# A change to a kernel

A Trainium2 kernel in raw Bass. Each change is traced through the code before it is run; then its result is given, and at the end why.

## The inputs

The reference program's inputs, by name, type and shape:

~~~text
x: float32 [12500, 16]
src: int32 [400000]
dst: int32 [400000]
edge_attr_8: float32 [400000, 8]
node_vec1: float32 [12500, 1]
L0_gnn_W1: float32 [16, 96]
L0_gnn_a_src1: float32 [3, 32]
L0_gnn_a_dst1: float32 [3, 32]
L0_gnn_b1: float32 [96]
L0_gnn_W2: float32 [96, 32]
L0_gnn_a_src2: float32 [1, 32]
L0_gnn_a_dst2: float32 [1, 32]
L0_gnn_b2: float32 [32]
L0_gnn_Wf: float32 [32, 16]
L0_gnn_bf: float32 [16]
L1_gnn_W1: float32 [16, 32]
L1_gnn_b1: float32 [32]
L1_gnn_gamma: float32 [32]
L1_gnn_beta: float32 [32]
L1_gnn_W2: float32 [32, 16]
L1_gnn_b2: float32 [16]
L2_gnn_W1: float32 [64, 32]
L2_gnn_b1: float32 [64]
L2_gnn_W2: float32 [16, 64]
L2_gnn_b2: float32 [16]
L3_gnn_W_msg_tp: float32 [16, 8, 16]
L3_gnn_W_msg_lin: float32 [16, 16]
L3_gnn_W_upd_tp: float32 [16, 16, 16]
L3_gnn_W_upd_lin: float32 [16, 16]
~~~

## The kernel

This version passes the check below. Parts that the changes do not touch are left out, as marked.

~~~python
import numpy as np
import concourse.bass as bass
from concourse import mybir
from contextlib import ExitStack
F32 = mybir.dt.float32
BF16 = mybir.dt.bfloat16
F16 = mybir.dt.float16
I32 = mybir.dt.int32
ALU = mybir.AluOpType
ACT = mybir.ActivationFunctionType
AX = mybir.AxisListType
P = 128
N, E = 12500, 400000
LANE = E // P
CH = 125
NCH = LANE // CH
PAIRS = NCH // 2
GRP = 5
NG = CH // GRP
DG = 4
DC = DG * GRP
SG = NG - DG
SC = SG * GRP
LS = NCH * SC
NT = 100
NP = NT * P
# ... lines 27 to 30 left out
PC = 40
PARTS, PART_T = 2, mybir.dt.float32r
NB = PC // BE
PCH = CH - PC
# ... lines 35 to 44 left out
        self.eng, self.sem, self.n, self.base, self.starts = eng, sem, 0, [], []
# ... lines 46 to 60 left out
def over_chunks(eng, body, chain=None, per=0):
    with eng.Fori(0, PAIRS) as j:
        if chain:
            chain.enter(j, 2 * per)
        body(2 * j, 0, j)
        body(2 * j + 1, 1, j)
        if chain:
            chain.leave(PAIRS, 2 * per)
    body(NCH - 1, 0, PAIRS)
# ... lines 70 to 75 left out
class Ctx:
    def __init__(self, nc, stack):
        self.nc, self.stack, self.count = nc, stack, 0
# ... lines 79 to 82 left out
    def sem(self, name):
        sem = self.stack.enter_context(self.nc.semaphore(name))
        self.stack.callback(self.nc.sync.sem_clear, sem)
        return sem
    def pool_dma_sem(self, name):
        sem = self.stack.enter_context(self.nc.semaphore(name))
# ... lines 89 to 91 left out
    def dram(self, name, shape, dt=F32):
        return self.nc.dram_tensor(name, shape, dt).ap()
def scope(k):
    return Ctx(k.nc, k.stack.enter_context(ExitStack()))
def node_linear(k, name, src, w, out, K, M):
    groups = NT // GRP
    with ExitStack() as st:
        c = Ctx(k.nc, st)
        stage = [c.sb(f"{name}_stage{b}", [P, GRP, K]) for b in range(2)]
# ... lines 101 to 103 left out
        staged, transposed, copied, product, evacuated = (
# ... lines 105 to 126 left out
            def _(a):
                def copy(n, b):
                    a.wait_ge(transposed, n + 1)
                    a.activation(tT[b][:, :], pT[b][:, 0:GRP * P], ACT.Copy).then_inc(copied, 1)
                with a.Fori(0, groups // 2) as j:
                    copy(2 * j, 0)
                    copy(2 * j + 1, 1)
# ... lines 134 to 172 left out
            def _(v):
                ch = Chain(v, step)
                ch(v.tensor_reduce(mean[:, :], x[:, :, :], axis=AX.X, op=ALU.add))
                ch(v.tensor_scalar(mean[:, :], mean[:, :], 1.0 / D, None, ALU.mult))
                ch(v.tensor_tensor(x[:, :, :], x[:, :, :], bc(mean[:, :], [P, NT, D], 2), ALU.subtract))
                ch(v.tensor_tensor(sq[:, :, :], x[:, :, :], x[:, :, :], ALU.mult))
                ch(v.tensor_reduce(var[:, :], sq[:, :, :], axis=AX.X, op=ALU.add))
                v.tensor_scalar(var[:, :], var[:, :], 1.0 / D, 1e-5, ALU.mult, ALU.add).then_inc(var_ready, 1)
                v.wait_ge(sd_ready, 1)
                ch(v.reciprocal(var[:, :], sd[:, :]))
                ch(v.tensor_tensor(out[:, :, :], x[:, :, :], bc(var[:, :], [P, NT, D], 2), ALU.mult))
            @block.scalar
            def _(a):
                a.wait_ge(var_ready, 1)
                a.activation(sd[:, :], var[:, :], ACT.Sqrt).then_inc(sd_ready, 1)
# ... lines 188 to 194 left out
            def _(v):
                ch = Chain(v, step)
                ch(v.tensor_tensor(x[:, :, :], x[:, :, :], bc(bias, shape, 1), ALU.add))
                v.tensor_scalar(tmp[:, :, :], x[:, :, :], 0.0, None, ALU.min).then_inc(neg, 1)
                ch(v.tensor_scalar(x[:, :, :], x[:, :, :], 0.0, SELU_SCALE, ALU.max, ALU.mult))
                v.wait_ge(exps, 1)
                ch(v.tensor_scalar(tmp[:, :, :], tmp[:, :, :], 1.0, SELU_ALPHA * SELU_SCALE,
                                   ALU.subtract, ALU.mult))
                ch(v.tensor_tensor(x[:, :, :], x[:, :, :], tmp[:, :, :], ALU.add))
            @block.scalar
            def _(a):
                a.wait_ge(neg, 1)
                a.activation(tmp[:, :, :], tmp[:, :, :], ACT.Exp).then_inc(exps, 1)
def store_nodes(k, name, parts, table):
    with ExitStack() as st:
        c = Ctx(k.nc, st)
        stored = c.sem(name + "_stored")
        with k.nc.Block() as block:
            @block.sync
            def _(s):
                at = 0
                view = table[0:NP, :].rearrange("(t p) f -> p t f", p=P)
                for part in parts:
                    w = part.shape[2]
                    s.dma_start(view[:, :, at:at + w], part).then_inc(stored, 16)
                    at += w
                s.wait_ge(stored, 16 * len(parts))
# ... lines 222 to 226 left out
            def _(v):
                body(v, Chain(v, step))
def lane_carries(k, name, last, F, order, op, scans):
    with ExitStack() as st:
# ... lines 231 to 237 left out
        got, sent = c.pool_dma_sem(name + "_got"), c.pool_dma_sem(name + "_sent")
        buf, table = k.lanes[0:P, 0:F], k.carried[0:P + 1, 0:F]
        scanned = 2 if op == ALU.add else 3
        with k.nc.Block() as block:
# ... lines 242 to 255 left out
            def _(g):
                g.indirect_dma_start(out=ends[:, :], out_offset=None, in_=scans[0:E, :],
                                     in_offset=bass.IndirectOffsetOnAxis(ap=order["mend_from"][:, 0:1], axis=0)
                                     ).then_inc(got, 16)
                g.wait_ge(step, scanned + 1)
                g.indirect_dma_start(out=scans, in_=ends[:, :], in_offset=None,
                                     out_offset=bass.IndirectOffsetOnAxis(ap=order["mend_to"][:, 0:1], axis=0)
                                     ).then_inc(sent, 16)
                g.wait_ge(sent, 16)
            @block.sync
            def _(s):
                with k.nc.allow_non_contiguous_dma("transpose of a small tile"):
                    s.dma_start(buf, last).then_inc(out_sem, 16)
                    s.wait_ge(out_sem, 16)
                    s.dma_start(T[:, :], buf.rearrange("p f -> f p")).then_inc(in_sem, 16)
                    s.dma_start(whole[:, :], order["whole_row"].to_broadcast([F, P])).then_inc(in_sem, 16)
                    s.wait_ge(step, scanned)
                    s.dma_start(table[0:P, :].rearrange("p f -> f p"), T[:, :]).then_inc(shifted, 16)
                    s.wait_ge(shifted, 16)
                    s.dma_start(carried[1:P, :], table[0:P - 1, :]).then_inc(back, 16)
def mend_tables(k, name, order, first_id):
    tab = k.dram(name + "_tab", [NP, 3])
    with ExitStack() as st:
# ... lines 279 to 281 left out
        to = c.sb(name + "_to", [P, 1])
# ... lines 283 to 289 left out
        got, step = c.pool_dma_sem(name + "_got"), c.sem(name + "_step")
        with k.nc.Block() as block:
            @block.gpsimd
            def _(g):
                g.indirect_dma_start(out=row[:, :], out_offset=None, in_=tab,
                                     in_offset=bass.IndirectOffsetOnAxis(ap=first_id[:, 0:1], axis=0)
                                     ).then_inc(got, 16)
            @block.vector
            def _(v):
                ch = Chain(v, step)
                v.wait_ge(got, 16)
                ch(v.tensor_copy(order["mend_from"][:, :], row[:, 0:1]))
                ch(v.tensor_tensor(row[:, 1:2], row[:, 1:2], k.part[:, :], ALU.is_equal))
                ch(v.tensor_tensor(row[:, 1:2], row[:, 1:2], row[:, 2:3], ALU.mult))
                ch(v.tensor_scalar(spare[:, :], k.part[:, :], float(E), None, ALU.add))
                ch(v.tensor_tensor(to[:, :], row[:, 0:1], spare[:, :], ALU.subtract))
                ch(v.tensor_tensor(to[:, :], to[:, :], row[:, 1:2], ALU.mult))
                ch(v.tensor_tensor(to[:, :], to[:, :], spare[:, :], ALU.add))
                ch(v.tensor_copy(order["mend_to"][:, :], to[:, :]))
def extract(k, name, scans, order, out, F, op):
    with ExitStack() as st:
# ... lines 311 to 313 left out
        staged, joined = ([c.sem(f"{name}_{s}{b}") for b in range(2)] for s in ("staged", "joined"))
        got = [c.pool_dma_sem(f"{name}_got{b}") for b in range(2)]
        shape = [P, XT, F]
        with k.nc.Block() as block:
            @block.gpsimd
            def _(g):
                def step(i, b, j):
                    g.wait_ge(joined[b], j + 1)
                    g.tensor_copy(si[b][:, :], order["end"][:, cols(i, XT)]).then_inc(staged[b], 1)
                    g.wait_ge(staged[b], j + 1)
                    g.nop(nofuse=True)
                    for t in range(XT):
                        g.indirect_dma_start(out=gs[b][:, t, :], out_offset=None, in_=scans[0:E, :],
                                             in_offset=bass.IndirectOffsetOnAxis(ap=si[b][:, t:t + 1], axis=0)
                                             ).then_inc(got[b], 16)
# ... lines 329 to 332 left out
            def _(v):
                for b in range(2):
                    v.sem_inc(joined[b], 1)
                def step(i, b, j):
                    v.wait_ge(got[b], (j + 1) * (16 * XT))
# ... lines 338 to 346 left out
def spread(k, name, values, F, table, first):
    view = table_view(k, F, E + NP)
    with ExitStack() as st:
# ... lines 350 to 352 left out
        staged = c.sem(name + "_staged")
        sent, got = c.pool_dma_sem(name + "_sent"), c.pool_dma_sem(name + "_got")
        with k.nc.Block() as block:
            @block.gpsimd
            def _(g):
                with g.Fori(0, NT // XT) as i:
                    g.tensor_copy(si[:, :], k.by_dst["begin"][:, cols(i, XT)]).then_inc(staged, 1)
                    g.tensor_copy(sv[:, :, :], values[:, cols(i, XT), :]).then_inc(staged, 1)
                    g.wait_ge(staged, 2 * i + 2)
                    g.nop(nofuse=True)
                    for t in range(XT):
                        g.indirect_dma_start(out=view, in_=sv[:, t, :], in_offset=None,
                                             out_offset=bass.IndirectOffsetOnAxis(ap=si[:, t:t + 1], axis=0)
                                             ).then_inc(sent, 16)
                    g.wait_ge(sent, (i + 1) * (16 * XT))
                    g.nop(nofuse=True)
                g.indirect_dma_start(out=first, out_offset=None, in_=table,
                                     in_offset=bass.IndirectOffsetOnAxis(ap=k.first_dst[:, 0:1], axis=0)
                                     ).then_inc(got, 16)
# ... lines 372 to 381 stand in the diff
            g.sem_inc(begun, 1)
# ... lines 383 to 410 stand in the diff
        t = Ctx(k.nc, st)
        iota_i = t.sb("iota_i", [P, P], I32)
        part_i = t.sb("part_i", [P, 1], I32)
        part_one = t.sb("part_one", [P, P])
        lane_first = t.sb("lane_first", [P, 1], I32)
        loaded, made, step, whole_out = (t.sem(s) for s in ("su_loaded", "su_made", "su_step", "su_whole"))
        xclear = t.sem("su_xclear")
        with k.nc.Block() as block:
            @block.sync
            def _(s):
                s.dma_start(c.dst_i[:, :], dst.rearrange("(p c) -> p c", p=P)).then_inc(loaded, 16)
                s.dma_start(c.src_i[:, :], src.rearrange("(p c) -> p c", p=P)).then_inc(loaded, 16)
                s.wait_ge(xclear, 2)
                with k.nc.allow_non_contiguous_dma("one value of each lane"):
                    s.dma_start(lane_first[1:P, :],
                                dst.rearrange("(p c) -> p c", p=P)[0:P - 1, LANE - 1:LANE]).then_inc(loaded, 16)
# ... lines 427 to 435 left out
            def _(g):
                g.iota(iota_i[:, :], pattern=[[1, P]], base=0, channel_multiplier=0).then_inc(step, 1)
                g.iota(part_i[:, :], pattern=[[0, 1]], base=0, channel_multiplier=1).then_inc(step, 1)
            @block.vector
            def _(v):
# ... lines 441 to 460 left out
                v.tensor_reduce(c.whole[:, :], c.keep_d[:, :], axis=AX.X, op=ALU.min).then_inc(made, 1)
# ... lines 462 to 494 left out
            def _(pe):
                pe.matmul(pt[:, 0:NT], k.before[:, :], counts[:, :], start=True, stop=True)
                pe.matmul(pt[:, NT:2 * NT], k.ones[:, :], counts[:, :], start=True, stop=True).then_inc(summed, 1)
            @block.gpsimd
            def _(g):
                g.iota(idx[:, :], pattern=[[P, NT]], base=E, channel_multiplier=1).then_inc(iotad, 1)
# ... lines 501 to 545 left out
def scan_chunk(v, ch, data, keep, carry, F, op=ALU.mult, op1=ALU.add, at=0):
# ... lines 547 to 553 left out
    return steps, max(n for _, n, _ in steps)
def histograms(k, c, name):
# ... lines 556 to 562 left out
    cleared, ready, used, counted, zero_made, zeroed = (
# ... lines 564 to 575 left out
    def vector(v, ch, i, q, b, landed):
        start, n, _ = steps[q]
        v.wait_ge(used, i * len(steps) + q + 1)
        for first in range(0, n, GRP):
# ... lines 580 to 583 left out
            for o, (lo, hi) in enumerate(digits_of):
                v.tensor_tensor(oh_lo[o][b][:, part, :], bc(lo[:, at], [P, m, P], 2),
                                bc(k.iota[:, :], [P, m, P], 1), ALU.is_equal).then_inc(ready, 1)
                v.tensor_tensor(oh_hi[o][b][:, part, :], bc(hi[:, at], [P, m, NT], 2),
                                bc(k.iota[:, 0:NT], [P, m, NT], 1), ALU.is_equal).then_inc(ready, 1)
    def vector_last(v):
        v.wait_ge(used, NCH * len(steps) + 2)
# ... lines 591 to 598 left out
    def tensor(pe, i, q, b):
        start, n, direct = steps[q]
        pe.wait_ge(ready, i * made[-1] + made[q])
# ... lines 602 to 629 left out
def gat_gather(k, name, table, F, heads, edges, maxes, carry, side):
    FX = F - heads
    with ExitStack() as st:
        c = Ctx(k.nc, st)
        G = [c.sb(f"{name}_G{b}", [P, CH, F]) for b in range(2)]
        S = [c.sb(f"{name}_S{b}", [P, CH, heads]) for b in range(2)]
        stage = [c.sb(f"{name}_stage{b}", [P, CH], I32) for b in range(2)]
        neg = c.sb(name + "_neg", [P, CH])
        side = side(k, c, name + "h")
        staged = [c.sem(f"{name}_staged{b}") for b in range(2)]
        got = [c.pool_dma_sem(f"{name}_got{b}") for b in range(2)]
        stored = [c.sem(f"{name}_stored{b}") for b in range(2)]
        scanned, step = c.sem(name + "_scanned"), c.sem(name + "_step")
        begun = c.sem(name + "_begun")
# ... lines 644 to 659 stand in the diff
                ch(v.memset(carry[:, 0:heads], -BIG))
                side.vector_first(v)
                def chunk(i, b, j):
                    side.vector_chunk(v, ch, i, b, lambda n: v.wait_ge(begun, i * NG + n // GRP + 1))
                    v.wait_ge(stored[b], (j + 1) * 32)
                    ch(v.tensor_scalar(neg[:, :], k.keep_d[:, cols(i)], 1.0, BIG, ALU.subtract, ALU.mult))
                    v.wait_ge(got[b], (j + 1) * (16 * CH))
                    for h in range(heads):
                        ch.loose(v.tensor_tensor_scan(S[b][:, :, h], neg[:, :], G[b][:, :, FX + h],
# ... lines 669 to 672 left out
                over_chunks(v, chunk, ch, 1 + heads + side.chained)
                side.vector_last(v)
            @block.tensor
            def _(pe):
                side.tensor_first(pe)
                over_chunks(pe, lambda i, b, j: side.tensor_chunk(pe, i, b))
            @block.scalar
            def _(a):
                side.scalar(a)
            @block.sync
# ... lines 683 to 694 stand in the diff
    FX = F - heads
    FO = heads * FX + heads
    with ExitStack() as st:
        c = Ctx(k.nc, st)
        G = [c.sb(f"{name}_G{b}", [P, CH, F]) for b in range(2)]
# ... lines 700 to 704 left out
        stored = [c.sem(f"{name}_stored{b}") for b in range(2)]
        scanned, step, logits, probs = (c.sem(name + s) for s in ("_scanned", "_step", "_logits", "_probs"))
        with k.nc.Block() as block:
            @block.sync
            def _(s):
                for b in range(2):
                    s.sem_inc(stored[b], 16)
                def load(i, b):
                    s.dma_start(G[b][:, :, :],
# ... lines 714 to 716 left out
                def chunk(i, b, j, more):
                    s.wait_ge(scanned, i + 1)
                    s.dma_start(rows(scans)[:, cols(i), :], W[b][:, :, :]).then_inc(stored[b], 16)
                    if more:
                        load(i + 2, b)
# ... lines 722 to 732 left out
            def _(v):
# ... lines 734 to 759 left out
                over_chunks(v, chunk, ch, 5 + 3 * heads + FO)
            @block.scalar
            def _(a):
                def chunk(i, b, j):
                    a.wait_ge(logits, i + 1)
                    a.activation(W[b][:, :, heads * FX:FO], W[b][:, :, heads * FX:FO], ACT.Exp).then_inc(probs, 1)
                over_chunks(a, chunk)
def gcn_gather(k, name, table, values, left, scans, carry, side):
    with ExitStack() as st:
        c = Ctx(k.nc, st)
        G = [c.sb(f"{name}_G{b}", [P, CH, D]) for b in range(2)]
        stage = [c.sb(f"{name}_stage{b}", [P, PCH], I32) for b in range(2)]
        staged = [c.sem(f"{name}_staged{b}") for b in range(2)]
        got = [c.pool_dma_sem(f"{name}_got{b}") for b in range(2)]
        stored = [c.sem(f"{name}_stored{b}") for b in range(2)]
        scanned, step = c.sem(name + "_scanned"), c.sem(name + "_step")
        side = side(k, c, name + "h")
        match = Match(k, c, name + "m", left)
        with k.nc.Block() as block:
# ... lines 779 to 785 stand in the diff
                ch(v.memset(carry[:, 0:D], 0.0))
                match.vector_first(v, ch, values)
                side.vector_first(v)
                def chunk(i, b, j):
                    match.heat(v, i, 0)
                    v.wait_ge(stored[b], (j + 1) * 16)
                    for m in range(max(NB + 1, side.groups)):
# ... lines 793 to 798 left out
                        if 1 <= m <= NB:
                            match.empty(v, G[b], i, m - 1)
                    v.wait_ge(match.emptied, (i + 1) * NB + 2)
                    v.wait_ge(got[b], (j + 1) * (16 * PCH))
                    for f in range(D):
                        ch.loose(v.tensor_tensor_scan(G[b][:, :, f], k.keep_d[:, cols(i)], G[b][:, :, f],
                                                      carry[:, f:f + 1], ALU.mult, ALU.add))
                    ch.wait()
                    v.tensor_copy(carry[:, 0:D], G[b][:, CH - 1, :]).then_inc(scanned, 1)
# ... lines 808 to 811 left out
            def _(pe):
                match.tensor_first(pe)
                side.tensor_first(pe)
                def chunk(i, b, j):
                    for m in range(max(NB + 1, side.groups)):
                        if m < side.groups:
                            side.tensor_rows(pe, i, side.ranges[0][0] + m)
                        if m < NB:
                            match.multiply(pe, i, m)
                        if 1 <= m <= NB:
                            match.collapse(pe, i, m - 1)
                        if m < side.groups:
                            side.tensor(pe, i, side.ranges[0][0] + m, False)
                over_chunks(pe, chunk)
            @block.scalar
            def _(a):
                side.scalar(a)
            @block.sync
# ... lines 830 to 847 stand in the diff
    per = 3
    steps = -(-SG // per)
    pB = [c.ps(f"{name}_pB{b}", [P, 2048]) for b in range(2)]
    junk = [c.sb(f"{name}_junk{g}", [P, (g + 1) * P]) for g in range(GRP)]
# ... lines 852 to 855 left out
    def vector(v, ch, i, q, b, landed):
        n = len(groups(q)) * GRP
        ch(v.tensor_copy(src_f[:, 0:n], k.src_i[:, bass.ds(i * CH + DC + q * per * GRP, n)]))
# ... lines 859 to 869 left out
        v.sem_inc(used, 1)
# ... lines 871 to 879 left out
    return LongSteps(vector, tensor, steps, steps + SG * (GRP + 1), tensor_first=lambda pe: pe.sem_inc(used, 2))
def count_before_group(k, c, name, q0, groups, table_in):
# ... lines 882 to 884 left out
    table = k.free_place
# ... lines 886 to 892 left out
    def vector(v, ch, i, q):
# ... lines 894 to 907 left out
        v.tensor_tensor(k.rank[:, at], r5[:, :], k.rank[:, at], ALU.add).then_inc(ranked, 1)
# ... lines 909 to 912 left out
    def tensor_rows(pe, i, q):
        for g in range(GRP):
            at = bass.ds(i * CH + q * GRP + g, 1)
# ... lines 916 to 918 left out
    def tensor(pe, i, q, direct):
# ... lines 920 to 922 left out
        for g in range(GRP):
            mm = pe.matmul(pR[:, g * NT:(g + 1) * NT], loT[:, g, :], table[:, :], start=True, stop=True)
# ... lines 925 to 928 left out
        mm.then_inc(added, 1)
    def scalar(a):
        with a.Fori(0, NCH * groups + 1) as n:
            a.wait_ge(added, n + 1)
# ... lines 933 to 941 stand in the diff
            g.nop(nofuse=True)
# ... lines 943 to 948 stand in the diff
        src_f = c.sb(name + "_src_f", [P, NCH, PC])
        turned = c.ps(name + "_turned", [PC, NCH * P])
        node = c.sb(name + "_node", [PC, NCH * P], I32)
        part = c.sb(name + "_part", [PC, NCH * P], I32)
        both = c.sb(name + "_both", [PC, 2, NCH * P], F16)
        staged, transposed, step, stored = (c.sem(name + s) for s in ("_staged", "_transposed", "_step", "_stored"))
        with k.nc.Block() as block:
            @block.tensor
            def _(pe):
                pe.wait_ge(staged, 1)
                for i in range(NCH):
                    mm = pe.transpose(turned[:, i * P:(i + 1) * P], src_f[:, i, :], k.ident[:, :])
                mm.then_inc(transposed, 1)
            @block.vector
            def _(v):
                ch = Chain(v, step)
                v.tensor_copy(src_f[:, :, :], k.src_i[:, :].rearrange("p (i c) -> p i c", c=CH)[:, :, PCH:CH]
                              ).then_inc(staged, 1)
                v.wait_ge(transposed, 1)
                ch(v.tensor_copy(node[:, :], turned[:, :]))
                ch(v.tensor_scalar(part[:, :], node[:, :], 7, MR - 1, ALU.logical_shift_right, ALU.bitwise_and))
                ch(v.tensor_copy(both[:, 1, :], part[:, :]))
                ch(v.tensor_scalar(part[:, :], node[:, :], 10, 7, ALU.logical_shift_right, ALU.logical_shift_left))
                ch(v.tensor_scalar(node[:, :], node[:, :], P - 1, None, ALU.bitwise_and))
                ch(v.tensor_tensor(both[:, 0, :], node[:, :], part[:, :], ALU.add))
            @block.sync
            def _(s):
                s.wait_ge(step, 6)
                for h in range(2):
                    s.dma_start(k.match[h].rearrange("i (c l) -> c i l", l=P),
                                both[:, h, :].rearrange("c (i l) -> c i l", l=P)).then_inc(stored, 16)
                s.wait_ge(stored, 32)
class Match:
# ... lines 982 to 988 left out
        self.first = c.sb(name + "_first", [P, MJ])
# ... lines 990 to 997 left out
    def vector_first(self, v, ch, values):
# ... lines 999 to 1012 left out
        v.sem_inc(self.masked, 2)
        v.sem_inc(self.emptied, 2)
    def tensor_first(self, pe):
        pe.sem_inc(self.multiplied, 2)
        pe.sem_inc(self.folded, 2)
        pe.wait_ge(self.split, 1)
    def load(self, s, i, m):
        at = slice(m * BE * P, (m + 1) * BE * P)
        for h in range(2):
            s.dma_start(self.row[:, h, at],
                        self.k.match[h][bass.ds(i, 1), at].to_broadcast([P, BE * P])).then_inc(self.rows_in[m], 16)
# ... lines 1024 to 1065 left out
class DirectSums:
# ... lines 1067 to 1090 left out
    def vector(self, v, k, M, i, d, b):
# ... lines 1092 to 1099 left out
        v.tensor_tensor(self.wide[b][:, :, :], bc(self.oh_hi[b][:, :], [P, NT, D], 2),
                        M[:, bass.ds(d, 1), 0:D].to_broadcast([P, NT, D]), ALU.mult).then_inc(self.made, 1)
    def tensor(self, pe, i, d, b):
        pe.wait_ge(self.made, (i * DC + d) * 2 + 2)
        self.products(pe, b, False)
    def vector_last(self, v, out):
        v.wait_ge(self.added, NCH * DC + 2)
# ... lines 1107 to 1109 left out
def release_messages(g, b, j, sent, mfree):
    g.wait_ge(sent[b], (j + 1) * (16 * SC))
    g.nop(nofuse=True).then_inc(mfree[b], 1)
def sheaf_edges(k, name, table, scans, messages, first, carry, w1, b1, w2, b2, direct, wide):
    F = D + 1
    with ExitStack() as st:
        c = Ctx(k.nc, st)
        G = [c.sb(f"{name}_G{b}", [P, CH, F]) for b in range(2)]
        X = [c.sb(f"{name}_X{b}", [P, CH, F]) for b in range(2)]
        M = [c.sb(f"{name}_M{b}", [P, CH, F]) for b in range(2)]
        O = c.sb(name + "_O", [P, CH, D])
        stage = [c.sb(f"{name}_stage{b}", [P, CH], I32) for b in range(2)]
        rstage = [c.sb(f"{name}_rstage{b}", [P, SC], I32) for b in range(2)]
# ... lines 1123 to 1135 left out
        staged = [c.sem(f"{name}_staged{b}") for b in range(2)]
        rstaged = [c.sem(f"{name}_rstaged{b}") for b in range(2)]
        got = [c.pool_dma_sem(f"{name}_got{b}") for b in range(2)]
        free = [c.sem(f"{name}_free{b}") for b in range(2)]
        sent = [c.pool_dma_sem(f"{name}_sent{b}") for b in range(2)]
        mfree = [c.sem(f"{name}_mfree{b}") for b in range(2)]
        loaded = [c.sem(f"{name}_loaded{b}") for b in range(2)]
        stored = c.sem(name + "_stored")
        messaged, scanned, step, paired, transposed, copied, hidden, relued, vectored, evacuated = (
            c.sem(name + s) for s in ("_messaged", "_scanned", "_step", "_paired", "_transposed", "_copied",
                                      "_hidden", "_relued", "_vectored", "_evacuated"))
        HALF = GRP * P // 2
# ... lines 1148 to 1161 stand in the diff
                    gather(2 * j + 2, 0, j + 1)
                    release_messages(g, 0, j, sent, mfree)
                    scatter(2 * j + 1, 1, j)
# ... lines 1165 to 1171 stand in the diff
                scatter(NCH - 1, 0, PAIRS)
                g.wait_ge(sent[0], 16 * SC * (PAIRS + 1))
            @block.vector
            def _(v):
                for b in range(2):
                    v.sem_inc(free[b], 1)
# ... lines 1178 to 1183 left out
                def reflect(out, y, n):
                    tmp = T[:, :, 1, :]
                    ch(v.tensor_tensor(tmp, y, V[:, :, n, :], ALU.mult))
                    ch(v.tensor_reduce(dot[:, :], tmp, axis=AX.X, op=ALU.add))
                    ch(v.tensor_tensor(dot[:, :], dot[:, :], dots[:, :, n], ALU.mult))
                    take_off(out, y, n, dot[:, :])
                def chunk(i, b, j, direct_before):
# ... lines 1191 to 1195 left out
                    v.wait_ge(got[b], (j + 1) * (16 * CH))
# ... lines 1197 to 1200 left out
                    def evacuate(q):
                        v.wait_ge(vectored, i * NG + q + 1)
# ... lines 1203 to 1214 left out
                    def group_step(q, half=None):
                        v.wait_ge(transposed, i * NG + q + 1)
                        pair_group(q + 1)
                        v.wait_ge(evacuated, i * NG + q)
# ... lines 1219 to 1223 left out
                    v.wait_ge(transposed, i * NG + 1)
# ... lines 1225 to 1237 left out
                    v.wait_ge(evacuated, i * NG + (NG - 1))
                    group_dots(NG - 2)
                    evacuate(NG - 1)
                    v.wait_ge(evacuated, (i + 1) * NG)
# ... lines 1242 to 1247 left out
                    if direct_before:
                        v.wait_ge(sums.made, i * (2 * DC))
                    A = T[:, :, 0, :]
                    v.wait_ge(mfree[b], j + 1)
# ... lines 1252 to 1280 left out
            def _(pe):
                def chunk(i, direct_before):
# ... lines 1283 to 1301 left out
                    def group_step(q, d=None, half=0):
# ... lines 1303 to 1306 left out
                        pe.wait_ge(copied, i * NG + q + 2)
# ... lines 1308 to 1316 left out
                    pe.wait_ge(evacuated, i * NG + (NG - 1))
# ... lines 1318 to 1323 left out
                with pe.Fori(0, DC // 2) as m:
                    sums.tensor(pe, NCH - 1, 2 * m, 0)
                    sums.tensor(pe, NCH - 1, 2 * m + 1, 1)
            @block.scalar
            def _(a):
# ... lines 1329 to 1335 left out
                def chunk(i, b, j):
                    copy(i * NG)
                    with a.Fori(0, NG - 1) as q:
                        relu(i * NG + q)
                        copy(i * NG + q + 1)
                    relu(i * NG + (NG - 1))
                over_chunks(a, chunk)
            @block.sync
# ... lines 1344 to 1363 stand in the diff
        c = Ctx(k.nc, st)
        G = [c.sb(f"{name}_G{b}", [P, SC, F]) for b in range(2)]
        O = [c.sb(f"{name}_O{b}", [P, SC, D]) for b in range(2)]
        prev = c.sb(name + "_prev", [P, 1])
        loaded = [c.sem(f"{name}_loaded{b}") for b in range(2)]
        stored = [c.sem(f"{name}_stored{b}") for b in range(2)]
# ... lines 1370 to 1372 left out
        with k.nc.Block() as block:
            @block.sync
            def _(s):
                for b in range(2):
                    s.sem_inc(stored[b], 16)
                if find_keep:
                    s.wait_ge(cleared, 1)
                    with k.nc.allow_non_contiguous_dma("one value of each lane"):
                        s.dma_start(prev[1:P, :], rows(messages, LS)[0:P - 1, LS - 1, D:D + 1]).then_inc(prevd, 16)
                def load(i, b):
                    s.dma_start(G[b][:, :, :], rows(messages, LS)[:, cols(i, SC), :]).then_inc(loaded[b], 16)
                def chunk(i, b, j, more):
                    s.wait_ge(scanned, i + 1)
                    s.dma_start(rows(scans, LS)[:, cols(i, SC), :], O[b][:, :, :]).then_inc(stored[b], 16)
                    if more:
                        load(i + 2, b)
# ... lines 1389 to 1403 left out
            def _(v):
# ... lines 1405 to 1409 left out
                def chunk(i, b, j):
# ... lines 1411 to 1422 left out
                    v.tensor_copy(carry[:, 0:D], O[b][:, SC - 1, :]).then_inc(scanned, 1)
                    v.wait_ge(scanned, i + 1)
                over_chunks(v, chunk, ch, D + extra)
                if find_keep:
                    v.tensor_reduce(k.whole[:, :], k.keep_s[:, :], axis=AX.X, op=ALU.min).then_inc(whole, 1)
def product_edges(k, name, attr, messages, first, w, direct, wide):
    with ExitStack() as st:
# ... lines 1430 to 1432 left out
        M = [c.sb(f"{name}_M{b}", [P, CH, D]) for b in range(2)]
        rstage = [c.sb(f"{name}_rstage{b}", [P, SC], I32) for b in range(2)]
# ... lines 1435 to 1440 left out
        rstaged = [c.sem(f"{name}_rstaged{b}") for b in range(2)]
        sent = [c.pool_dma_sem(f"{name}_sent{b}") for b in range(2)]
        mfree = [c.sem(f"{name}_mfree{b}") for b in range(2)]
        loaded = [c.sem(f"{name}_loaded{b}") for b in range(2)]
        dfree, used, step, outered, transposed, copied, product, silued = (
            c.sem(name + s) for s in ("_dfree", "_used", "_step", "_outered", "_transposed", "_copied",
                                      "_product", "_silued"))
        norm = 1.0 / float(np.float32(np.sqrt(D * DE)))
        with k.nc.Block() as block:
            @block.gpsimd
            def _(g):
# ... lines 1452 to 1458 stand in the diff
                    scatter(2 * j + 1, 1, j)
                    release_messages(g, 1, j, sent, mfree)
                scatter(NCH - 1, 0, PAIRS)
                g.wait_ge(sent[0], 16 * SC * (PAIRS + 1))
            @block.vector
            def _(v):
                ch = Chain(v, step)
                ch(v.memset(begin[:, :], 0.0))
                def chunk(i, b, j):
# ... lines 1468 to 1472 left out
                    def outer_products(q):
                        at = bass.ds(q * GRP, GRP)
                        v.wait_ge(transposed, i * NG + q + 1)
# ... lines 1476 to 1480 left out
                    v.wait_ge(silued, i * NG + DG)
# ... lines 1482 to 1487 left out
                    v.wait_ge(sums.made, (i + 1) * (2 * DC))
                    v.wait_ge(outered, (i + 1) * NG)
                    v.sem_inc(dfree, 1)
                    v.sem_inc(used, 1)
                v.sem_inc(dfree, 2)
# ... lines 1493 to 1496 left out
            def _(pe):
                pe.sem_inc(transposed, 1)
# ... lines 1499 to 1510 left out
                def chunk(i, b, j):
                    with pe.Fori(0, DG + 1) as q:
                        transpose(i * NG + q)
                        multiply(i * NG + q)
                    with pe.Fori(0, DC // 2) as m:
                        for half in range(2):
                            n = i * NG + 2 * m + (DG + 1 + half)
                            transpose(n)
                            sums.tensor(pe, i, 2 * m + half, half)
                            multiply(n)
                sums.tensor_first(pe)
                over_chunks(pe, chunk)
            @block.scalar
            def _(a):
                def chunk(i, b, j):
                    a.wait_ge(mfree[b], j + 1)
                    a.wait_ge(dfree, i + 1)
                    a.nop(nofuse=True)
                    with a.Fori(0, NG) as q:
                        n = i * NG + q
# ... lines 1531 to 1533 left out
                        a.activation(M[b][:, bass.ds(q * GRP, GRP), :],
                                     pM[:, 0:GRP * D].rearrange("p (g d) -> p g d", g=GRP), ACT.Silu,
                                     scale=norm).then_inc(silued, 1)
                over_chunks(a, chunk)
            @block.sync
            def _(s):
# ... lines 1540 to 1554 stand in the diff
        k.src_i = k.sb("src_i", [P, LANE], I32)
        k.keep_d = k.sb("keep_d", [P, LANE])
        k.ident = k.sb("ident", [P, P])
        k.iota = k.sb("iota", [P, P])
        k.part = k.sb("part", [P, 1])
        k.before = k.sb("before", [P, P])
# ... lines 1561 to 1566 left out
        k.first_dst = k.sb("first_dst", [P, 1], I32)
# ... lines 1568 to 1571 left out
        first = k.sb("first", [P, SPREAD_F])
        k.by_dst = new_order(k, "by_dst")
        k.by_src = new_order(k, "by_src")
        k.lanes = k.dram("lanes", [P, 51])
        k.spread_buf = k.dram("spread_buf", [SPREAD_SIZE])
        scan16 = k.dram("scan16", [E + P, D])
        k.match = [k.dram(f"match{h}", [NCH, PC * P], F16) for h in range(2)]
        k.carried = k.dram("carried", [P + 1, 51])
        tab16 = k.dram("tab16", [NP, D])
        tab16b = k.dram("tab16b", [NP, D])
# ... lines 1582 to 1587 stand in the diff
            c = Ctx(nc, s12)
            with ExitStack() as s0:
                k.dst_i = Ctx(nc, s0).sb("dst_i", [P, LANE], I32)
                setup(k, x, src, dst)
                digits(k, "ds", k.src_i, k.src_lo, k.src_hi)
            match_rows(k, "mr")
            with ExitStack() as s2:
                k.h2 = Ctx(nc, s2).sb("h2", [P, NT, C2 + 2])
                gat1(k, w, dst, carry, first, y)
# ... lines 1597 to 1602 stand in the diff
        with nc.Block() as block:
            @block.sync
            def _(s):
                s.dma_start(out[0:FULL * P, :].rearrange("(t p) f -> p t f", p=P),
                            k.x[:, 0:FULL, :]).then_inc(stored, 16)
                s.dma_start(out[FULL * P:N, :], k.x[0:REST, FULL, :]).then_inc(stored, 16)
                s.wait_ge(stored, 32)
def load_small(k, name, copies):
    with ExitStack() as st:
        loaded = Ctx(k.nc, st).sem(name + "_loaded")
        with k.nc.Block() as block:
            @block.sync
            def _(s):
                with k.nc.allow_non_contiguous_dma("small weights"):
                    for dst, src in copies:
                        s.dma_start(dst, src).then_inc(loaded, 16)
                s.wait_ge(loaded, 16 * len(copies))
def row_bc(ap, n=P):
    return ap.rearrange("(a f) -> a f", a=1).to_broadcast([n, ap.shape[0]])
def gat1(k, w, dst, carry, first, y):
    nc = k.nc
    F = D + H1
# ... lines 1625 to 1708 left out
            def _(a):
                a.wait_ge(logits, 1)
                a.activation(pself[:, :, :], pself[:, :, :], ACT.Exp).then_inc(probs, 1)
# ... lines 1712 to 1727 left out
def gat2(k, w, carry, first, y):
    nc = k.nc
    F = C2 + 1
# ... lines 1731 to 1762 left out
def root_inverse(k, name, src, out, floor):
    with ExitStack() as st:
        c = Ctx(k.nc, st)
        t = c.sb(name + "_t", [P, NT])
        ready, rooted, done = c.sem(name + "_ready"), c.sem(name + "_rooted"), c.sem(name + "_done")
        with k.nc.Block() as block:
            @block.vector
            def _(v):
                v.tensor_scalar(t[:, :], src, floor, None, ALU.max).then_inc(ready, 1)
                v.wait_ge(rooted, 1)
                v.reciprocal(out, t[:, :]).then_inc(done, 1)
            @block.scalar
            def _(a):
                a.wait_ge(ready, 1)
                a.activation(t[:, :], t[:, :], ACT.Sqrt).then_inc(rooted, 1)
# ... lines 1778 to 1821 left out
def batch_norm_relu(k, name, h, b1, gamma, beta, HG):
    with ExitStack() as st:
# ... lines 1824 to 1829 left out
        step, ready, summed, rooted = (c.sem(name + s) for s in ("_step", "_ready", "_summed", "_rooted"))
# ... lines 1831 to 1833 left out
            def _(pe):
                for n in range(2):
                    pe.wait_ge(ready, n + 1)
                    pe.matmul(pS[:, n * HG:(n + 1) * HG], k.ones[:, :], part[:, :],
                              start=True, stop=True).then_inc(summed, 1)
            @block.scalar
            def _(a):
                a.wait_ge(ready, 3)
                a.activation(var[:, :], var[:, :], ACT.Sqrt).then_inc(rooted, 1)
# ... lines 1843 to 1889 left out
            ch(v.tensor_tensor(xd[:, :, D], k.by_dst["count"][:, :], k.by_src["count"][:, :], ALU.add))
# ... lines 1891 to 1917 left out
def product(k, w, carry, first, y, scan16, messages, attr):
# ... lines 1919 to 1922 left out
    with ExitStack() as st:
# ... lines 1924 to 1956 left out
        with ExitStack() as s3:
            c3 = Ctx(nc, s3)
            summed, silued = c3.sem("pa_summed"), c3.sem("pa_silued")
            with nc.Block() as block:
                @block.vector
                def _(v):
                    v.tensor_tensor(u[:, :, :], u[:, :, :], y[:, :, :], ALU.add).then_inc(summed, 1)
                @block.scalar
                def _(a):
                    a.wait_ge(summed, 1)
                    a.activation(u[:, :, :], u[:, :, :], ACT.Silu, scale=norm_upd).then_inc(silued, 1)
# ... lines 1968 to 1994 left out
~~~

## The check

Each version is built for the chip and then run in the instruction-level simulator with its race detector on. The run must end, and the outputs must be finite and agree with the reference within bounds. A version can fail by a data race, a semaphore race, a deadlock, NaN or inf, wrong values, a read of memory that it has not written, or a refusal by the build. The simulator fills memory that was never written with NaN and refuses most reads of bytes that still belong to an earlier tile.

## Change 1, to the kernel above

~~~diff
--- before.py
+++ after.py
@@ -372,10 +372,9 @@
                 g.wait_ge(got, 16)
 def table_view(k, F, n):
     return k.spread_buf[0:n * F].rearrange("(r f) -> r f", f=F)
-def gather_column_loop(g, k, i, j, b, table, G, stage, staged, freed, credit, got, index, count=CH, begun=None):
+def gather_column_loop(g, i, j, b, table, G, stage, staged, freed, credit, got, count=CH, begun=None):
     g.wait_ge(freed[b], (j + 1) * credit)
-    g.tensor_copy(stage[b][:, 0:count], index[:, bass.ds(i * CH, count)]).then_inc(staged[b], 1)
-    g.wait_ge(staged[b], j + 1)
+    g.wait_ge(staged[b], (j + 1) * 16)
     g.nop(nofuse=True)
     for t in range(count):
         if begun and t % GRP == 0:
@@ -383,28 +382,8 @@
         g.indirect_dma_start(out=G[b][:, t, :], out_offset=None, in_=table,
                              in_offset=bass.IndirectOffsetOnAxis(ap=stage[b][:, t:t + 1], axis=0)
                              ).then_inc(got[b], 16)
-AHEAD = 5
-def stage_first(g, stage, staged, index, count=CH):
-    g.tensor_copy(stage[0][:, 0:count], index[:, 0:count]).then_inc(staged[0], count - AHEAD)
-def gather_and_stage(g, i, j, b, table, G, stage, staged, freed, credit, got, index, count=CH, begun=None, first=False,
-                     last=False):
-    g.wait_ge(freed[b], (j + 1) * credit)
-    g.wait_ge(staged[b], (j + 1) * (count - AHEAD))
-    g.nop(nofuse=True)
-    for t in range(count):
-        if t == AHEAD and not first and not last:
-            g.wait_ge(got[1 - b], (j + b) * (16 * count))
-            g.nop(nofuse=True)
-        if t >= AHEAD and not last:
-            n = count - AHEAD
-            start, stop = (t - AHEAD) * count // n, (t - AHEAD + 1) * count // n
-            g.tensor_copy(stage[1 - b][:, start:stop], index[:, bass.ds((i + 1) * CH + start, stop - start)]
-                          ).then_inc(staged[1 - b], 1)
-        if begun and t % GRP == 0:
-            g.sem_inc(begun, 1)
-        g.indirect_dma_start(out=G[b][:, t, :], out_offset=None, in_=table,
-                             in_offset=bass.IndirectOffsetOnAxis(ap=stage[b][:, t:t + 1], axis=0)
-                             ).then_inc(got[b], 16)
+def load_indices(s, index, stage, staged, i, b, first=0, count=CH):
+    s.dma_start(stage[b][:, 0:count], index[:, bass.ds(i * CH + first, count)]).then_inc(staged[b], 16)
 def setup(k, x, src, dst):
     c = k
     with ExitStack() as st:
@@ -644,16 +623,8 @@
         with k.nc.Block() as block:
             @block.gpsimd
             def _(g):
-                def chunk(i, b, j, first=False, last=False):
-                    gather_and_stage(g, i, j, b, table, G, stage, staged, stored, 32, got, k.src_i, begun=begun,
-                                     first=first, last=last)
-                stage_first(g, stage, staged, k.src_i)
-                chunk(0, 0, 0, first=True)
-                with g.Fori(0, PAIRS - 1) as j:
-                    chunk(2 * j + 1, 1, j)
-                    chunk(2 * j + 2, 0, j + 1)
-                chunk(NCH - 2, 1, PAIRS - 1)
-                chunk(NCH - 1, 0, PAIRS, last=True)
+                over_chunks(g, lambda i, b, j: gather_column_loop(
+                    g, i, j, b, table, G, stage, staged, stored, 32, got, begun=begun))
             @block.vector
             def _(v):
                 ch = Chain(v, step)
@@ -683,12 +654,20 @@
             def _(s):
                 for b in range(2):
                     s.sem_inc(stored[b], 32)
-                def chunk(i, b, j):
+                    load_indices(s, k.src_lanes, stage, staged, b, b)
+                def chunk(i, b, more=True):
                     s.wait_ge(scanned, i + 1)
+                    if more:
+                        load_indices(s, k.src_lanes, stage, staged, i + 2, b)
                     s.dma_start(edges.rearrange("p (c f) -> p c f", f=F)[:, cols(i), :],
                                 G[b][:, :, :]).then_inc(stored[b], 16)
                     s.dma_start(rows(maxes)[:, cols(i), :], S[b][:, :, :]).then_inc(stored[b], 16)
-                over_chunks(s, chunk)
+                with s.Fori(0, PAIRS - 1) as j:
+                    chunk(2 * j, 0)
+                    chunk(2 * j + 1, 1)
+                chunk(NCH - 3, 0)
+                chunk(NCH - 2, 1, False)
+                chunk(NCH - 1, 0, False)
                 s.wait_ge(stored[0], 32 * (PAIRS + 2))
                 s.wait_ge(stored[1], 32 * (PAIRS + 1))
 def gat_weigh(k, name, F, heads, edges, scans, first, carry):
@@ -779,7 +758,7 @@
             @block.gpsimd
             def _(g):
                 over_chunks(g, lambda i, b, j: gather_column_loop(
-                    g, k, i, j, b, table, G, stage, staged, stored, 16, got, k.src_i, PCH))
+                    g, i, j, b, table, G, stage, staged, stored, 16, got, PCH))
             @block.vector
             def _(v):
                 ch = Chain(v, step)
@@ -830,18 +809,23 @@
             def _(s):
                 for b in range(2):
                     s.sem_inc(stored[b], 16)
-                def chunk(i, b, more=True):
+                    load_indices(s, k.src_lanes, stage, staged, b, b, 0, PCH)
+                def chunk(i, b, more=True, index=True):
                     if more:
                         for m in range(NB):
                             match.reload(s, i, m)
                     s.wait_ge(scanned, i + 1)
+                    if index:
+                        load_indices(s, k.src_lanes, stage, staged, i + 2, b, 0, PCH)
                     s.dma_start(rows(scans)[:, cols(i), :], G[b][:, :, :]).then_inc(stored[b], 16)
                 for m in range(NB):
                     match.load(s, 0, m)
-                with s.Fori(0, PAIRS) as j:
+                with s.Fori(0, PAIRS - 1) as j:
                     chunk(2 * j, 0)
                     chunk(2 * j + 1, 1)
-                chunk(NCH - 1, 0, False)
+                chunk(NCH - 3, 0)
+                chunk(NCH - 2, 1, True, False)
+                chunk(NCH - 1, 0, False, False)
                 s.wait_ge(stored[0], 16 * (PAIRS + 2))
                 s.wait_ge(stored[1], 16 * (PAIRS + 1))
 def count_in_group(k, c, name):
@@ -933,9 +917,8 @@
             a.activation(table[:, :], pT[:, 0:NT], ACT.Copy).then_inc(copied, 1)
     return Side(vector, tensor, 3, [(q0, q0 + groups, False)], tensor_first=tensor_first, scalar=scalar,
                 tensor_rows=tensor_rows)
-def scatter_column_loop(g, k, i, j, b, view, M, stage, staged, ready, sent, parts=1):
-    g.tensor_copy(stage[b][:, :], k.rank[:, bass.ds(i * CH + DC, SC)]).then_inc(staged[b], 1)
-    g.wait_ge(staged[b], j + 1)
+def scatter_column_loop(g, i, j, b, view, M, stage, staged, ready, sent, parts=1):
+    g.wait_ge(staged[b], (j + 1) * 16)
     for t in range(SC):
         if parts == 1 and t == 0 or parts > 1 and t % GRP == 0:
             g.wait_ge(ready, i + 1 if parts == 1 else i * NG + (DG + t // GRP + 1))
@@ -943,6 +926,15 @@
         g.indirect_dma_start(out=view, in_=M[b][:, DC + t, :], in_offset=None,
                              out_offset=bass.IndirectOffsetOnAxis(ap=stage[b][:, t:t + 1], axis=0)
                              ).then_inc(sent[b], 16)
+def store_ranks(k):
+    with ExitStack() as st:
+        stored = Ctx(k.nc, st).sem("sr_stored")
+        with k.nc.Block() as block:
+            @block.sync
+            def _(s):
+                s.dma_start(k.rank_lanes.rearrange("p (i c) -> p i c", c=CH)[:, :, DC:CH],
+                            k.rank[:, :].rearrange("p (i c) -> p i c", c=CH)[:, :, DC:CH]).then_inc(stored, 16)
+                s.wait_ge(stored, 16)
 def match_rows(k, name):
     with ExitStack() as st:
         c = Ctx(k.nc, st)
@@ -1148,14 +1140,13 @@
         with k.nc.Block() as block:
             @block.gpsimd
             def _(g):
-                def gather(i, b, j, first=False, last=False):
-                    gather_and_stage(g, i, j, b, table, G, stage, staged, free, 1, got, k.src_i, first=first, last=last)
+                def gather(i, b, j):
+                    gather_column_loop(g, i, j, b, table, G, stage, staged, free, 1, got)
                 def scatter(i, b, j):
-                    scatter_column_loop(g, k, i, j, b, messages, M, rstage, rstaged, messaged, sent)
+                    scatter_column_loop(g, i, j, b, messages, M, rstage, rstaged, messaged, sent)
                 for b in range(2):
                     g.sem_inc(mfree[b], 1)
-                stage_first(g, stage, staged, k.src_i)
-                gather(0, 0, 0, first=True)
+                gather(0, 0, 0)
                 with g.Fori(0, PAIRS - 1) as j:
                     gather(2 * j + 1, 1, j)
                     scatter(2 * j, 0, j)
@@ -1165,7 +1156,7 @@
                     release_messages(g, 1, j, sent, mfree)
                 gather(NCH - 2, 1, PAIRS - 1)
                 scatter(NCH - 3, 0, PAIRS - 1)
-                gather(NCH - 1, 0, PAIRS, last=True)
+                gather(NCH - 1, 0, PAIRS)
                 release_messages(g, 0, PAIRS - 1, sent, mfree)
                 scatter(NCH - 2, 1, PAIRS - 1)
                 release_messages(g, 1, PAIRS - 1, sent, mfree)
@@ -1344,20 +1335,28 @@
             def _(s):
                 s.sem_inc(stored, 16)
                 def load(i, b):
+                    load_indices(s, k.src_lanes, stage, staged, i, b)
                     s.dma_start(X[b][:, :, :], rows(table_view(k, F, E))[:, cols(i), :]).then_inc(loaded[b], 16)
-                def chunk(i, b, j, more):
+                def load_ranks(i, b, j):
+                    s.wait_ge(mfree[b], j + 1)
+                    load_indices(s, k.rank_lanes, rstage, rstaged, i, b, DC, SC)
+                def chunk(i, b, more, ranks=None):
                     s.wait_ge(scanned, i + 1)
                     s.dma_start(rows(scans)[:, cols(i), :], O[:, :, :]).then_inc(stored, 16)
                     if more:
                         load(i + 2, b)
+                    if ranks:
+                        load_ranks(*ranks)
                 load(0, 0)
                 load(1, 1)
+                load_ranks(0, 0, 0)
+                load_ranks(1, 1, 0)
+                chunk(0, 0, True)
                 with s.Fori(0, PAIRS - 1) as j:
-                    chunk(2 * j, 0, j, True)
-                    chunk(2 * j + 1, 1, j, True)
-                chunk(NCH - 3, 0, PAIRS - 1, True)
-                chunk(NCH - 2, 1, PAIRS - 1, False)
-                chunk(NCH - 1, 0, PAIRS, False)
+                    chunk(2 * j + 1, 1, True, (2 * j + 2, 0, j + 1))
+                    chunk(2 * j + 2, 0, True, (2 * j + 3, 1, j + 1))
+                chunk(NCH - 2, 1, False, (NCH - 1, 0, PAIRS))
+                chunk(NCH - 1, 0, False)
                 s.wait_ge(stored, 16 * (NCH + 1))
 def src_order_scan(k, name, messages, scans, carry, F, find_keep):
     with ExitStack() as st:
@@ -1452,7 +1451,7 @@
                 for b in range(2):
                     g.sem_inc(mfree[b], 1)
                 def scatter(i, b, j):
-                    scatter_column_loop(g, k, i, j, b, messages, M, rstage, rstaged, silued, sent, NG)
+                    scatter_column_loop(g, i, j, b, messages, M, rstage, rstaged, silued, sent, NG)
                 with g.Fori(0, PAIRS) as j:
                     scatter(2 * j, 0, j)
                     release_messages(g, 0, j, sent, mfree)
@@ -1540,15 +1539,23 @@
                 def load(i, b):
                     s.dma_start(X[b][:, :, :], rows(table_view(k, D, E))[:, cols(i), :]).then_inc(loaded[b], 16)
                     s.dma_start(A[b][:, :, :], rows(attr)[:, cols(i), :]).then_inc(loaded[b], 16)
+                def load_ranks(i, b, j):
+                    s.wait_ge(mfree[b], j + 1)
+                    load_indices(s, k.rank_lanes, rstage, rstaged, i, b, DC, SC)
                 def next_load(i, b):
                     s.wait_ge(used, i + 1)
                     load(i + 2, b)
                 load(0, 0)
                 load(1, 1)
+                load_ranks(0, 0, 0)
+                load_ranks(1, 1, 0)
                 with s.Fori(0, PAIRS - 1) as j:
                     next_load(2 * j, 0)
+                    load_ranks(2 * j + 2, 0, j + 1)
                     next_load(2 * j + 1, 1)
+                    load_ranks(2 * j + 3, 1, j + 1)
                 next_load(NCH - 3, 0)
+                load_ranks(NCH - 1, 0, PAIRS)
 def program(nc, x, src, dst, attr, w, out):
     with ExitStack() as st:
         k = Ctx(nc, st)
@@ -1582,6 +1589,8 @@
         messages = k.dram("messages", [P * LS, D + 1])
         messages2 = k.dram("messages2", [P * LS, D])
         k.rank = k.sb("rank", [P, LANE], I32)
+        k.src_lanes = src.rearrange("(p c) -> p c", p=P)
+        k.rank_lanes = k.dram("rank_lanes", [P, LANE], I32)
         k.src_lo, k.src_hi = (k.sb(n, [P, LANE], BF16) for n in ("src_lo", "src_hi"))
         k.src_direct = k.sb("src_direct", [P, NT])
         with ExitStack() as s12:
@@ -1597,6 +1606,7 @@
                 gat2(k, w, carry, first, y)
             gcn(k, w, carry, y, scan16, tab16, tab16b)
         k.keep_s = k.sb("keep_s", [P, LS])
+        store_ranks(k)
         sheaf(k, w, carry, first, y, scan16, messages)
         product(k, w, carry, first, y, scan16, messages2, attr)
         stored = k.sem("out_stored")
~~~

### Trace

1. The hunks in order.
 - `gather_column_loop`: loses `k`, `index` and the Pool `tensor_copy`; waits `staged[b]` at `(j + 1) * 16`.
 - `stage_first` and `gather_and_stage` removed; `load_indices` added (sync DMA from DRAM to `stage[b]`, +16 on `staged[b]`).
 - `gat_gather`: Pool uses `over_chunks`; sync preloads two chunks, then loads chunk `i + 2`.
 - `gcn_gather`: the same with `PCH`; the last trips are peeled.
 - `scatter_column_loop`: loses its copy from `k.rank`; waits 16s.
 - `store_ranks`: `k.rank` to DRAM `rank_lanes`.
 - `sheaf_edges`: plain gathers; sync loads `stage` and `rstage`, and waits on `mfree`.
 - `product_edges`: sync loads `rstage`.
 - `program`: `src_lanes`, `rank_lanes`, and the call of `store_ranks`.

2. Constants: LANE = 3125, CH = 125, NCH = 25, PAIRS = 12, NG = 25, DC = 20, SC = 105, PCH = 85.

3. Argument order. The gat call is `g, i, j, b, table, G, stage, staged, stored, 32, got, begun=begun`, the gcn call ends `stored, 16, got, PCH`, and the sheaf call ends `free, 1, got`. All match `(..., freed, credit, got, count, begun)`. The scatter calls match `(g, i, j, b, view, M, stage, staged, ready, sent, parts)`, with product passing `NG` as `parts`. `load_indices(s, ..., b, b, 0, PCH)` gives i = b, first = 0, count = 85; `i, b, DC, SC` gives columns i*125+20 to i*125+124. The last slice, i = 24, ends at column 3125, the exact edge. Destination widths are 125, 85 and 105 on buffers of those widths. No mismatch.

4. Are the indices the same bytes as before? `k.src_lanes = src.rearrange("(p c) -> p c", p=P)` is the view setup loads into `c.src_i`, which is I32, by a sync DMA. A cast during DMA would need the GpSimd queue, and that existing load is on sync into I32, so no cast arises. Whether the left-out setup lines alter `src_i` afterwards is not printed; the printed uses only read it. `src` is an input, so its bytes exist from the start.

5. `gat_gather`, who overwrites `stage[b]`? Preload: stage 0 and 1, `staged` 16 each. Pool chunk 0: `stored[0]` >= 32 from `sem_inc`, `staged[0]` >= 16, 125 gathers. Vector waits `got[0]` >= 2000 in chunk 0; `scanned` reaches 1 later in that chunk (increment line left out, but sync's `scanned, i + 1` is the same wait as before). Sync then loads chunk 2 into stage 0. Could gathers of chunk 0 still be reading stage 0? All 125 have completed through `got`, vector, `scanned`. The order is by semaphores, not queue position, so it holds.

6. Could two index DMAs be in flight on one `staged[b]`, so that a partial count satisfies a wait? The Trainium skill's DMA page warns that only the full 16 means all data has landed, and that two in-flight DMAs sharing a semaphore can fill the count early. Load i+2 is issued only after gathers of chunk i finished, which Pool issued after its wait on the full previous 16. One is in flight per semaphore; the waits 16, 32, ..., 208 are exact.

7. Trips in gat: j = 0..10 runs chunks 0..21 and loads 2..23; `chunk(NCH - 3, 0)` is chunk 22 and loads 24; 23 and 24 load nothing. Stage 0 gets 13 loads, stage 1 gets 12, as Pool consumes (13 even, 12 odd). Stores: all 25 chunks, so the final waits `32 * 14` and `32 * 13` are met. `begun` still rises 25 per chunk, matching `i * NG + n // GRP + 1`. Could `begun` lag in a cycle? Chunk i+2's gathers need `scanned` i+1 only, which needs nothing later. No cycle.

8. `gcn_gather`: chunks 0..21 reload and load indices, 22 does both with index 24, 23 reloads only, 24 neither. Match reloads stay at 0..23 as before. Index loads: 0, 1, then 2..24. Vector waits `got[b]` at `(j + 1) * (16 * PCH)` before `scanned`, so stage reuse is ordered. The new load sits after `scanned`, before the store; a DMA issue does not wait for the store. Closed.

9. `store_ranks`: the view is `[P, 25, 105]` on both sides, unit-step last dim, partition from dim 0. Columns i*125+0..19 of `rank_lanes` stay unwritten. Does any load read them? `load_indices(..., DC, SC)` starts at 20, so no. It runs after `gcn(...)` and waits `stored` 16 before its block ends, so the DRAM bytes have landed before sheaf. `k.rank` columns 20..124 come from the counting sides. Could sheaf alter `k.rank` after this snapshot? The printed rank write is `v.tensor_tensor(k.rank[:, at], ...)` in `count_before_group`; which calls carry that side is left out. The printed sheaf and product edge code only read ranks, so nothing shown changes them later.

10. `sheaf_edges`, stage. `load(0,0)`, `load(1,1)` fill both. `chunk(i, ...)` waits `scanned` i+1, then loads i+2. Vector waits `got[b]` for chunk i before raising `scanned`, so that stage is idle. Pool's `gather(2 * j + 2, 0, j + 1)` needs 16*(j+2) on `staged[0]`, put there by sync's chunk 2j.

11. `sheaf_edges`, ranks. `load_ranks(0,0,0)` and `(1,1,0)` need `mfree` >= 1; Pool raises both before its first gather, so no cycle at the start. Loop trip j: `chunk(2 * j + 1, 1, True, (2 * j + 2, 0, j + 1))` waits `mfree[0]` >= j+2. That comes from `release_messages(g, 0, j, ...)`, after scatter 2j and gather 2j+2. With j = 0: scatter 0 needs `rstaged[0]` 16 and `messaged` 1; gather 2 needs `free[0]` 2 and `staged[0]` 32, already loaded by sync's chunk 0. Sync has `scanned` >= 2, so vector is past chunk 1. Does gather 2 need a sync item behind the blocked wait? No: load 2 precedes it in sync's stream.

12. Second half: `chunk(2 * j + 2, 0, True, (2 * j + 3, 1, j + 1))`, j = 0, waits `scanned` 3. Can vector finish chunk 2 while sync stood at `mfree[0]` >= 2? Vector needs `got[0]` of gather 2, the stored O of chunk 1 (issued before that wait), X chunk 2 (loaded in chunk 0), and `mfree[0]` 2 itself. All are available. Then `mfree[1]` >= 2 needs scatter 1, with `rstaged[1]` 16 and `messaged` 2, present. Middle trip j = 5 needs release(0,5) after gather 12, whose indices came in sync's chunk 10; same shape.

13. Last: j = 10 gives chunk 21 (load 23, ranks 22) and chunk 22 (load 24, ranks 23 at `mfree[1]` 12, from release(1,10)). `chunk(23)` asks `mfree[0]` 13, from `release_messages(g, 0, PAIRS - 1)` after gather 24, whose indices were loaded. 1 + 12 releases = 13. Scatter 24 then waits `rstaged[0]` 208 = 13*16. Stores number 25, matching `16 * (NCH + 1)`.

14. WAR on `rstage[b]`: the release waits the full `sent[b]` before its `nop` increments `mfree[b]`. The PSUM page warns about a nop after an engine instruction, but here the preceding wait is on DMA completion, so the increment does follow it. Does a second waiter on `mfree` make a race? Increments still come only from Pool, and no clear occurs inside the block.

15. `product_edges`: sync waits `used` 2j+1, loads, then `mfree[0]` j+2 from release(0,j) directly after scatter 2j; this needs `silued` of chunk 2j only. The odd half needs `silued` of chunk 2j+1, whose inputs were loaded earlier. The end needs `mfree[0]` 13 from release(0,11) in the 12-trip loop. Scatter 24 reads ranks loaded there. No cycle. The `nop` that follows `ready` in the scatter stays, as does the one after `staged` in the gather.

16. Build: SBUF does not grow; DRAM gains one [128, 3125] table. Descriptors in `store_ranks` are about 3200 data runs over 16 engines, far under 65,535. Removed Pool copies take only their own `staged` increments with them; every remaining wait counts 16s. Register use in the longer sync loops cannot be derived from the printed lines.

17. Weighing: no fault was found. The riskiest access is sync's write of `rstage[b]` while Pool scatters may read it; `s.wait_ge(mfree[b], j + 1)` closes it. The snapshot of `k.rank` and sync's added waits leave the remaining doubt. Forecast: passes.

Verdict before the run: it passes the check (chance of passing: 88 in 100).

### Result

The version passed the check. It also gave the right result on a Trainium2 chip.

## Why change 1 passed

A near version read memory that it had not written, or went out of bounds:

~~~text
RuntimeError: Attempt to read data for sbuf tensor rank (id: 44) accessed memory that's partially uninitialized
~~~

From that version to this one:

~~~diff
--- before.py
+++ after.py
@@ -933,5 +933,6 @@
             @block.sync
             def _(s):
-                s.dma_start(k.rank_lanes, k.rank[:, :]).then_inc(stored, 16)
+                s.dma_start(k.rank_lanes.rearrange("p (i c) -> p i c", c=CH)[:, :, DC:CH],
+                            k.rank[:, :].rearrange("p (i c) -> p i c", c=CH)[:, :, DC:CH]).then_inc(stored, 16)
                 s.wait_ge(stored, 16)
 def match_rows(k, name):
~~~

The easiest place to break is `store_ranks`, which reads `k.rank` for all chunks in one DMA. Before the change, `scatter_column_loop` copied only `k.rank[:, bass.ds(i * CH + DC, SC)]`, which is columns 20 to 124 of each 125-column chunk. Columns 0 to 19 (DC = 20) belong to the direct sums, and no printed line gives them a rank.

The near version issued `s.dma_start(k.rank_lanes, k.rank[:, :])`. Its run stopped with "sbuf tensor rank ... partially uninitialized", which names the source of that DMA. The passing version slices both sides with `[:, :, DC:CH]`, so per partition it reads 25 runs of 105 written columns and none of the 25 × 20 others. The deciding rule comes from the message and the check: a DMA may not read bytes never written, even if nobody uses the copy.

The same gap stays in `rank_lanes`, but `load_indices(s, k.rank_lanes, rstage, rstaged, i, b, DC, SC)` starts at column 20 of each chunk, so it is never read. `s.wait_ge(stored, 16)` lands the store before sheaf. Reuse of `rstage[b]` is held by `s.wait_ge(mfree[b], j + 1)`, raised after the full `sent[b]` count.

The trace in hindsight. The forecast was right. Step 9 decided it: it put the written ranks in columns 20 to 124 and found that `load_indices` starts at 20. It asked about unwritten bytes only for `rank_lanes`; that the SBUF source has the same hole, and that reading it alone would fail, it left implicit. Recounted: 25 × 105 columns stored, 128 × 25 = 3200 runs, `mfree[0]` 1 + 12 = 13, `rstaged[0]` 13 × 16 = 208, 13 even and 12 odd loads. Steps 4, 5 and 9 rested partly on left-out lines (setup of `src_i`, the `scanned` increment, the calls of the counting sides). The pass settles the doubt in step 16 about registers for the build, and the right chip result supports the snapshot of `k.rank`.

To carry over. When a change replaces partial reads of a buffer by one bulk copy to DRAM, check that every column the copy reads was written, and that later loads from the copy stay inside the columns it stored.
